# A change to a kernel

A Trainium2 kernel in raw Bass. Each change is traced through the code before it is run; then its result is given, and at the end why.

## The inputs

From the reference program:

~~~python
kernel_name = 'mk_audio_tower_d1_tok_aud1d768_r4_21a514'
~~~

The reference program's inputs, by name, type and shape:

~~~text
x: float32 [64, 4000]
L0_tok_conv_w0: float32 [128, 1, 10]
L0_tok_ln_g0: float32 [128]
L0_tok_ln_b0: float32 [128]
L0_tok_conv_w1: float32 [128, 128, 3]
L0_tok_ln_g1: float32 [128]
L0_tok_ln_b1: float32 [128]
L0_tok_conv_w2: float32 [128, 128, 3]
L0_tok_ln_g2: float32 [128]
L0_tok_ln_b2: float32 [128]
L0_tok_conv_w3: float32 [128, 128, 3]
L0_tok_ln_g3: float32 [128]
L0_tok_ln_b3: float32 [128]
L0_tok_conv_w4: float32 [128, 128, 3]
L0_tok_ln_g4: float32 [128]
L0_tok_ln_b4: float32 [128]
L0_tok_conv_w5: float32 [128, 128, 2]
L0_tok_ln_g5: float32 [128]
L0_tok_ln_b5: float32 [128]
L0_tok_conv_w6: float32 [128, 128, 2]
L0_tok_ln_g6: float32 [128]
L0_tok_ln_b6: float32 [128]
L0_tok_fln_g: float32 [128]
L0_tok_fln_b: float32 [128]
L0_tok_proj_w: float32 [128, 192]
L0_tok_proj_b: float32 [192]
L0_attn_w_qkv: float32 [576, 192]
L0_attn_w_proj: float32 [192, 192]
L0_attn_b_proj: float32 [192]
L0_ffn_router_w: float32 [192, 8]
L0_ffn_w_gate: float32 [8, 192, 192]
L0_ffn_w_up: float32 [8, 192, 192]
L0_ffn_w_down: float32 [8, 192, 192]
L0_ffn_ws_gate: float32 [192, 768]
L0_ffn_ws_up: float32 [192, 768]
L0_ffn_ws_down: float32 [768, 192]
L0_ffn_sg_w: float32 [192, 1]
L0_ffn_sg_b: float32 [1]
~~~

## The kernel

This version passes the check below. Parts that the changes do not touch are left out, as marked.

~~~python
from contextlib import ExitStack
from math import sqrt
import numpy as np
import concourse.bass as bass
from concourse import mybir
ALU = mybir.AluOpType
ACT = mybir.ActivationFunctionType
F32 = mybir.dt.float32
BF16 = mybir.dt.bfloat16
F32R = mybir.dt.float32r
I32 = mybir.dt.int32
U32 = mybir.dt.uint32
AX = mybir.AxisListType
P = 128
# ... lines 15 to 20 left out
ROUND = 2 * GROUP
# ... lines 22 to 27 left out
PARTS = 3
class Layer:
    def __init__(self, n, taps, pos, row, per_chunk, chunks, first_tap):
        self.n, self.taps, self.pos, self.row = n, taps, pos, row
        self.per_chunk = per_chunk
        self.chunks = chunks
        self.cols = per_chunk * pos
        self.w = self.cols // 4
        self.first_tap = first_tap
# ... lines 37 to 44 left out
TOK = BATCH * L6.pos
TT = TOK // P
SEQ = L6.pos
D, HEADS, DH = 192, 12, 16
KD = D // 96
LANDMARKS = 64
# ... lines 51 to 57 stand in the diff
        self.eng, self.sem, self.base, self.n = eng, sem, 0, 0
    def done(self, ins):
        ins.then_inc(self.sem, 1)
        self.n += 1
    def settle(self):
        self.eng.wait_ge(self.sem, self.base + self.n)
    def at(self, base):
# ... lines 65 to 71 left out
        steps.done(nc.vector.scalar_tensor_tensor(out=u, in0=t, scalar=-0.5, in1=y, op0=ALU.mult, op1=ALU.mult))
        steps.settle()
        steps.done(nc.vector.scalar_tensor_tensor(out=y, in0=u, scalar=1.5, in1=y, op0=ALU.add, op1=ALU.mult))
# ... lines 75 to 86 left out
    rows = lambda l, s: step("rows", l, s)
# ... lines 88 to 94 left out
    def first(batch):
        return step("first", 0, batch // GROUP, batch % GROUP)
# ... lines 97 to 172 left out
    out, bank, held = [], 0, None
# ... lines 174 to 193 left out
    def __init__(self, rounds, per):
        self.pair = AHEAD + per["pair"] * rounds
        self.conv, self.sets = per["conv"] * rounds, per["norm"] * rounds
        self.scale, self.gelu = per["scale"] * rounds, per["gelu"] * rounds
# ... lines 198 to 201 left out
def conv_tower(nc, io, res, top):
    body, per = round_plan(False)
    last, _ = round_plan(True)
    sem = lambda n: top.enter_context(nc.semaphore(n))
# ... lines 206 to 223 left out
    scaled = sem("scaled")
# ... lines 225 to 227 left out
    ident, h6, lnp = res["ident"], res["h6"], res["lnp"]
    with ExitStack() as ctx:
        sb = lambda n, s, d=F32: ctx.enter_context(nc.sbuf_tensor(n, s, d))
        ps = ctx.enter_context(nc.psum_tensor("ps", [P, 8, 512], F32))
        ypair = [ps[:, 0:2, :], ps[:, 2:4, :]]
        spread = [ps[:, 4, :], ps[:, 5, :]]
# ... lines 234 to 264 left out
        rows = sb("rows", [96, 2, 400], BF16)
# ... lines 266 to 292 left out
        def batch_taken(plan, r, o, batch, of=0):
# ... lines 294 to 320 left out
        with nc.Block() as block:
# ... lines 322 to 405 left out
                def first(b, bank):
                    for h in range(2):
                        mm = pe.matmul(ypair[bank][:, h, 0:400], w0_stack[:, :],
                                       win[:, b * POS0 + h * 400:b * POS0 + h * 400 + 400], start=True, stop=True)
                    mm.then_inc(y_ready, 1)
# ... lines 411 to 475 left out
            def _(act):
                act.wait_ge(w_in, 48)
                def first(s, p, b, pair):
                    act.wait_ge(y_ready, pair + 1)
                    act.activation(h0[:, s, p, 0:POS0].rearrange("p (h t) -> p h t", h=2), ypair[b][:, :, 0:400],
                                   ACT.Gelu, scale=lnp[:, 0:1], bias=lnp[:, 1:2]).then_inc(y_taken, 1)
# ... lines 482 to 485 left out
                def run(plan, r, o):
                    for what, l, s, p, n in plan:
                        L = LAYERS.get(l)
# ... lines 489 to 508 left out
            def _(dve):
# ... lines 510 to 580 left out
                def run(plan, r, o):
                    for what, l, s, p, n in plan:
                        L = LAYERS.get(l)
# ... lines 584 to 615 left out
                            nc.vector.tensor_tensor(h, h, spread[n["scale"] % 2][:, 0:L.cols].rearrange(
                                "p (b t) -> p b t", t=L.pos), ALU.mult).then_inc(scaled, 1)
# ... lines 618 to 620 left out
                with dve.Fori(1, ROUNDS - 1) as r:
                    steps.at(start + each * r)
                    run(body, r, Origin(r, per))
                    assert steps.n == each
# ... lines 625 to 635 stand in the diff
        at, out = 0, {}
        for i in rows:
            out[i] = slice(at, at + self.width(i))
            at += self.width(i)
        return out, at
    def by_term(self, buffers, i):
        batch = next(n for n, rows in enumerate(self.batches) if i in rows)
        places, wide = self.places(self.batches[batch])
        full = buffers[batch][:, 0:self.terms * wide].rearrange("p (k n) -> p k n", k=self.terms)[:, :, places[i]]
# ... lines 645 to 660 stand in the diff
    def after(self, *jobs, times=1):
        add = lambda f: sum(f(j) for j in jobs)
        return Before(self.jobs + len(jobs) * times, self.sums + add(lambda j: len(j.batches)) * times, self.reduced + add(lambda j: len(j.reduced)) * times,
                      self.copied + add(lambda j: j.copied()) * times, self.pooled + add(lambda j: j.pooled) * times)
# ... lines 665 to 684 left out
def attention(nc, io, res, top):
    sem = lambda n: top.enter_context(nc.semaphore(n))
# ... lines 687 to 692 left out
    qkv_copied = [sem("qkv_copied0"), sem("qkv_copied1")]
    scores_ready = sem("scores_ready")
    exp_done = sem("exp_done")
    peaks = sem("peaks")
    eye_ready = sem("eye_ready")
# ... lines 698 to 700 left out
    row_done = sem("row_done")
    copied = sem("copied")
    cubic_ready = sem("cubic_ready")
    share_ready = sem("share_ready")
# ... lines 705 to 710 stand in the diff
    ident, h6, lnp, hidden = (res[k] for k in ("ident", "h6", "lnp", "hidden"))
    pick_ready = sem("pick_ready")
    pick_copied = res["pick_copied"] = sem("pick_copied")
    with ExitStack() as ctx:
        sb = lambda n, s, d=F32: ctx.enter_context(nc.sbuf_tensor(n, s, d))
        pick_f = sb("pick_f", [EXPERTS + 1, PICK_TILES, P])
        pt = ctx.enter_context(nc.psum_tensor("pt", [P, 4, 1024], F32))
        proj_w, qkv_w, out_w, proj_b, out_b = (res[k] for k in ("proj_w", "qkv_w", "out_w", "proj_b", "out_b"))
# ... lines 719 to 722 left out
        rowt = sb("rowt", [P, 2, HL * R * DH])
        for_pe = sb("for_pe", [P, 3 * HL * R * DH])
# ... lines 725 to 740 stand in the diff
        warm = sb("a_warm", [P, 1])
# ... lines 742 to 768 stand in the diff
                    pt[odd * BATCH:(odd + 1) * BATCH, 2 + t % 2, half * 512:half * 512 + 3 * HL * DH])
        def heads_turned(positions, half):
# ... lines 771 to 773 left out
        def pooled_row(job, i):
            at = job.places(job.by_pool)[0][i].start * job.terms
            size = job.width(i) * job.terms
            return from_pool[:, at:at + size].rearrange("p (a b k) -> p a b k", a=job.first(i).shape[1], k=job.terms)
        with nc.Block() as block:
            @block.tensor
            def _(pe):
# ... lines 781 to 796 left out
                for t in range(TT):
                    for n in range(2):
                        if t >= 2:
                            pe.wait_ge(qkv_copied[n], 2 * (t - 1))
                        for k in range(KD):
                            mm = pe.matmul(pt[:, 2 + t % 2, n * 512:n * 512 + 288], xhat_t[:, k, t * P:(t + 1) * P],
                                           qkv_w[:, k, n * 288:(n + 1) * 288], start=(k == 0), stop=(k == KD - 1))
                    mm.then_inc(qkv_ready, 1)
                def sums(job, at):
# ... lines 806 to 820 stand in the diff
                    sums(closing, at_iteration(n).after(squaring))
                sums(applying, at_applying)
                pe.wait_ge(out_lanes, 1)
                for i in range(SEQ):
                    at = i % (SEQ // 2) * P
                    mm = pe.transpose(pt[0:96, i // (SEQ // 2), at:at + P], attn[:, i, :], ident[:, :])
# ... lines 827 to 829 left out
                for t in range(TT):
                    for k in range(KD):
                        mm = pe.matmul(pt[:, 2 + t // 4, (t % 4 // 2) * 512 + (t % 2) * D:(t % 4 // 2) * 512 + (t % 2) * D + D],
# ... lines 833 to 835 left out
            def _(pool):
                pool.memset(eye[:, :, :], 0.0).then_inc(eye_ready, 1)
                pool.wait_ge(eye_ready, 1)
                pool.affine_select(out=eye[:, :, :], in_=eye[:, :, :], compare_op=ALU.not_equal, fill=1.0, base=0,
                                   pattern=[[1, R], [-1, R]], channel_multiplier=0).then_inc(eye_ready, 1)
# ... lines 841 to 846 stand in the diff
                starts = [[P, PICK_TILES], [1, P]]
# ... lines 848 to 852 left out
                def multiply(job, at):
# ... lines 854 to 856 left out
                    for i in job.sum_pe_pool:
                        pool.tensor_tensor(job.by_term(sum_buffers, i), job.first(i), job.second(i),
                                           ALU.mult).then_inc(pool_multiplied, 1)
                    for i in job.by_pool:
                        pool.tensor_tensor(pooled_row(job, i), job.first(i), job.second(i), ALU.mult).then_inc(pool_multiplied, 1)
# ... lines 862 to 869 stand in the diff
                with pool.Fori(0, PINV_ITERS) as n:
                    multiply(squaring, at_iteration(n))
# ... lines 872 to 875 left out
            def _(act):
# ... lines 877 to 885 left out
                def copies(job, at):
                    def mirror(rows):
                        for i in rows:
                            if i in job.mirrors():
                                act.wait_ge(row_done, at.reduced + job.reduced.index(i) + 1)
# ... lines 891 to 918 stand in the diff
                    act.copy(*heads_turned(0, half)).then_inc(heads_ready, 1)
            @block.vector
            def _(dve):
# ... lines 922 to 942 left out
                nc.vector.tensor_copy(xhat_t[:, :, :].rearrange("p k (i b) -> p k b i", i=SEQ),
# ... lines 944 to 960 stand in the diff
                            settled = steps.base + steps.n
                        if m >= 1:
                            dve.wait_ge(a_steps, settled - (m < n))
                            nc.vector.tensor_reduce(job.out(job.by_vector[m - 1]), ready, AX.X, ALU.add).then_inc(row_done, 1)
                        ready = products
                    for m, i in enumerate(job.by_pool):
                        dve.wait_ge(pool_multiplied, at.pooled + len(job.sum_pe_pool) + m + 1)
                        nc.vector.tensor_reduce(job.out(i), pooled_row(job, i), AX.X, ALU.add).then_inc(row_done, 1)
                    dve.wait_ge(row_done, at.reduced + len(job.reduced))
                    dve.wait_ge(copied, at.copied + job.copied())
                for t in range(TT):
                    dve.wait_ge(qkv_ready, t + 1)
                    for odd in range(2):
# ... lines 974 to 980 stand in the diff
                steps.settle()
                square = [P, HL, SEQ, SEQ]
# ... lines 983 to 991 left out
                steps.done(nc.vector.reciprocal(flat(rden), flat(den)))
                steps.settle()
# ... lines 994 to 1002 stand in the diff
                steps.settle()
                steps.done(nc.vector.scalar_tensor_tensor(out=den[:, :, :], in0=smat[:, :, 1:R, 0], scalar=ROOT, in1=den[:, :, :],
# ... lines 1005 to 1009 left out
                steps.done(nc.vector.tensor_reduce(scale[:, 0:1], padsum[:, :], AX.X, ALU.max))
                steps.settle()
# ... lines 1012 to 1025 stand in the diff
                    out=heads(e1), in0=heads(e2), scalar=scale[:, 1:2],
                    in1=eye[:, :, :].rearrange("p i j -> p (i j)").unsqueeze(1).broadcast_to([P, HL, R * R]),
                    op0=ALU.mult, op1=ALU.add).then_inc(e_ready, 1)
                dve.wait_ge(e_ready, 1)
                start = steps.n
# ... lines 1031 to 1045 stand in the diff
                dve.wait_ge(turned, 4)
                steps.done(nc.vector.tensor_copy(*heads_turned(1, 0)))
# ... lines 1048 to 1053 left out
def experts(nc, io, res, top):
    sem = lambda n: top.enter_context(nc.semaphore(n))
# ... lines 1056 to 1064 left out
    iota_ready = sem("iota_ready")
    hi_ready = sem("hi_ready")
    lo_ready = sem("lo_ready")
    up_ready = sem("up_ready")
    silu_done = sem("silu_done")
    act_ready = sem("act_ready")
# ... lines 1071 to 1074 left out
    scaled = sem("f_scaled")
    act_hi = sem("act_hi")
    act_lo = sem("act_lo")
    down_in = sem("down_in")
    down_hi = sem("down_hi")
    down_lo = sem("down_lo")
    down_done = sem("down_done")
    cross_done = sem("cross_done")
    out_ready = sem("out_ready")
# ... lines 1084 to 1086 left out
    N_HID = EXPERTS * HID + SHID
    MT = N_HID // P
    ROUTED_T = EXPERTS * HID // P
    NE = EXPERTS + 1
    HALF = TOK // 2
    REST = D - P
    ident, ident_b, hidden, pick = (res[k] for k in ("ident", "ident_b", "hidden", "expert_pick"))
    gate_w, up_w, router_w, gate_b = (res[k] for k in ("gate_w", "up_w", "router_w", "gate_b"))
    with ExitStack() as ctx:
        sb = lambda n, s, d=F32: ctx.enter_context(nc.sbuf_tensor(n, s, d))
        pf = ctx.enter_context(nc.psum_tensor("pf", [P, 4, 1024], F32))
# ... lines 1098 to 1100 left out
        SPLIT = 4
        w_hi = sb("w_hi", [P, SPLIT, 2, 3, P], F32R)
# ... lines 1103 to 1116 stand in the diff
        acts = sb("acts", [P, MT, TOK])
        HIGH = 3
        high, low = sb("acts_hi", [P, HIGH, TOK], F32R), sb("acts_lo", [P, HIGH, TOK], F32R)
        w_both = sb("down_both", [P, MT, 2, D], F32R)
        w_high, w_low = w_both[:, :, 0, :], w_both[:, :, 1, :]
# ... lines 1122 to 1131 left out
        in_use = lambda v: halves(v)[:, :, 0:HALF]
        raw = pf[:, 1, 896:896 + TT * NE]
# ... lines 1134 to 1140 stand in the diff
            @block.sync
            def _(sp):
# ... lines 1143 to 1146 left out
                sp.wait_ge(out_done, 16 * TT)
            @block.gpsimd
# ... lines 1149 to 1154 stand in the diff
                    for g in range(2):
                        pool.wait_ge(hi_ready, 2 * m + g + 1)
                        rounded, left_over = w_hi[:, m % SPLIT, g, :, :], w_lo[:, m % LOWS, g, :, :]
# ... lines 1158 to 1166 stand in the diff
                    pool.wait_ge(cross_done, t + 1)
                    pool.tensor_tensor(hidden[:, t, :], hidden[:, t, :], cross[:, t, :], ALU.add).then_inc(summed, 1)
            def spread_tile(pe, tile):
                for n in range(2):
                    mm = pe.matmul(spread[:, n * 512:n * 512 + HALF], pick[:, tile, :], mix_t[:, n * HALF:(n + 1) * HALF],
# ... lines 1172 to 1174 left out
            def _(pe):
                pe.wait_ge(f_pe, 1)
                pe.wait_ge(res["pick_copied"], 4)
                for j, a in reversed(X_TILES):
                    for t in range(TT):
                        mm = pe.transpose(pf[:, j, t * P:(t + 1) * P], xhat[:, t, a:a + P], ident[:, :])
# ... lines 1181 to 1186 stand in the diff
                        for t in range(TT):
                            tokens = slice(t * P, (t + 1) * P)
                            pe.matmul(raw[:, t * NE:(t + 1) * NE], xt[:, 0, tokens], router_w[:, 0, :], start=True, stop=False)
                            mm = pe.matmul(raw[:, t * NE:(t + 1) * NE], xt[0:REST, 1, tokens], router_w[0:REST, 1, :],
# ... lines 1191 to 1194 left out
                    if m == MT - 2:
                        pe.wait_ge(mix_parts, 3)
                        for t in range(TT):
                            mm = pe.matmul(up_out(m)[0:PICK_ROWS, t * P:(t + 1) * P], parts[:, t, :], ident_b[:, :], start=True, stop=True)
                        mm.then_inc(mix_turned, 1)
                    pe.wait_ge(lo_ready, 2 * (m + 1))
                    for g, out in enumerate((gate_out(m), up_out(m))):
                        if g == 1 and m == 1:
                            pe.wait_ge(logits_ready, 1)
                        if g == 1 and m == MT - 2:
# ... lines 1205 to 1211 stand in the diff
                                               start=(j == 0), stop=(j == len(products) - 1))
                        if g == 0 and m == MT - 1:
                            pe.wait_ge(silu_done, MT - 1)
                            spread_tile(pe, 0)
# ... lines 1216 to 1241 stand in the diff
                    for g in range(2):
                        act.copy(w_hi[:, m % SPLIT, g, :, :], whole(m, g)).then_inc(hi_ready, 1)
                act.wait_ge(res["f_in"], 16 * res["f_loads"])
# ... lines 1245 to 1247 left out
                act.copy(x[1][:, :], pf[:, 1, 0:TOK]).then_inc(x_high, 1)
                act.wait_ge(f_turned, 3)
                act.copy(x[0][:, :], pf[:, 0, 0:TOK]).then_inc(x_high, 1)
                act.copy(xt[:, 0, :], pf[:, 0, 0:TOK]).then_inc(xt_ready, 1)
# ... lines 1252 to 1258 stand in the diff
                    act.activation(halves(silu[m % 2][:, :]), in_use(gate_out(m)), ACT.Silu).then_inc(silu_done, 1)
                    if m + SPLIT - 1 < MT:
                        rounded(m + SPLIT - 1)
                    if DOWN_FIRST <= m < DOWN_FIRST + DOWN_STEPS:
# ... lines 1263 to 1273 stand in the diff
            @block.vector
            def _(dve):
                steps = Steps(dve, f_steps)
                over = lambda v, n=8: v.unsqueeze(2).broadcast_to([P, TT, n])
                def gated(m):
                    dve.wait_ge(silu_done, m + 1)
# ... lines 1280 to 1286 stand in the diff
                def remainder(m):
                    dve.wait_ge(act_hi, m + 1)
                    nc.vector.tensor_tensor(low[:, m % HIGH, :], full(m), high[:, m % HIGH, :].bitcast(F32), ALU.subtract).then_inc(act_lo, 1)
# ... lines 1290 to 1319 left out
                gated(1)
# ... lines 1321 to 1327 stand in the diff
                steps.done(nc.vector.reciprocal(peak[:, :], total[:, :]))
# ... lines 1329 to 1355 left out
                dve.wait_ge(mix_turned, 1)
# ... lines 1357 to 1367 stand in the diff
                    nc.vector.tensor_tensor(hidden[:, t, :], hidden[:, t, :], sums_of(t)[:, 0:D], ALU.add).then_inc(main_added, 1)
def shared_tensors(nc, ctx):
    sb = lambda n, s, d=F32: ctx.enter_context(nc.sbuf_tensor(n, s, d))
    return {"ident": sb("ident", [P, P]), "ident_b": sb("ident_b", [P, P], BF16),
# ... lines 1372 to 1374 left out
            "attention_in": ctx.enter_context(nc.semaphore("attention_in"))}
# ... lines 1376 to 1381 left out
    sb = lambda n, s, d=F32: ctx.enter_context(nc.sbuf_tensor(n, s, d))
    N = EXPERTS * HID + SHID
    res.update(hidden=sb("hidden", [P, TT, D]), proj_b=sb("proj_b", [P, D]), out_b=sb("out_b", [P, D]),
               gate_w=sb("gate_w", [P, 3, N]), up_w=sb("up_w", [P, 3, N]),
               router_w=sb("router_w", [P, 2, EXPERTS + 1]), gate_b=sb("gate_b", [P, 1]),
               f_in=ctx.enter_context(nc.semaphore("experts_in")), f_loads=5)
# ... lines 1388 to 1399 left out
        res = shared_tensors(nc, top)
# ... lines 1401 to 1404 left out
def kernel(**a):
# ... lines 1406 to 1430 left out
    for name, x in arrays.items():
        x = np.ascontiguousarray(x)
        sent[f"in_{name}"] = x
        io[name] = nc.dram_tensor(f"in_{name}", x.shape, mybir.dt.from_np(x.dtype), kind="ExternalInput").ap()
    io["out"] = nc.dram_tensor("out_tokens", (TOK, D), F32, kind="ExternalOutput").ap()
# ... lines 1436 to 1438 left out
~~~

## The check

Each version is built for the chip and then run in the instruction-level simulator with its race detector on. The run must end, and the outputs must be finite and agree with the reference within bounds. A version can fail by a data race, a semaphore race, a deadlock, NaN or inf, wrong values, a read of memory that it has not written, or a refusal by the build. The simulator fills memory that was never written with NaN and refuses most reads of bytes that still belong to an earlier tile.

## Change 1, to the kernel above

~~~diff
--- before.py
+++ after.py
@@ -51,7 +51,7 @@
 PADS = LANDMARKS - SEQ
 PINV_ITERS = 6
 EXPERTS, HID, SHID = 8, 192, 768
-PICK_ROWS = 2 * 32 + EXPERTS + 1
+PICK_ROWS = P
 PICK_TILES = EXPERTS * HID // P + 1
 class Steps:
     def __init__(self, eng, sem):
@@ -625,11 +625,11 @@
                 steps.at(start + each * (ROUNDS - 1))
                 run(last, ROUNDS - 1, Origin(ROUNDS - 1, per))
 class RowSums:
-    def __init__(self, terms, width, sum_pe, sum_pe_pool, by_vector, by_pool, first, second, out, mirror=None):
-        self.batches = [sum_pe + sum_pe_pool] if mirror else [sum_pe, sum_pe_pool]
-        self.terms, self.width = terms, width
+    def __init__(self, terms, width, sum_pe, sum_pe_pool, by_vector, by_pool, near, first, second, out, bank=0, mirror=None):
+        self.batches = [rows for rows in (sum_pe, sum_pe_pool) if rows]
+        self.terms, self.width, self.bank = terms, width, bank
         self.sum_pe, self.sum_pe_pool, self.by_vector, self.by_pool = sum_pe, sum_pe_pool, by_vector, by_pool
-        self.first, self.second, self.out, self.mirror = first, second, out, mirror
+        self.near, self.first, self.second, self.out, self.mirror = near, first, second, out, mirror
         self.reduced = by_vector + by_pool
         self.pooled = len(sum_pe_pool) + len(by_pool)
     def places(self, rows):
@@ -645,16 +645,20 @@
         return full.rearrange("p k (a b) -> p a b k", a=self.first(i).shape[1])
     def copies(self, bank, rows):
         places, wide = self.places(rows)
+        if self.mirror:
+            last = len(rows)
+            both = bank[:, 0:wide].rearrange("p (i h j) -> p i h j", i=last, h=self.first(0).shape[1])
+            whole, below = self.mirror(None)
+            yield whole, both.rearrange("p i h j -> p h i j")
+            yield below, both[:, :, :, last:].rearrange("p i h j -> p h i j")
+            return
         for i in rows:
-            src = bank[:, places[i]].rearrange("p (a b) -> p a b", a=self.first(i).shape[1])
-            yield self.out(i), src
-            if self.mirror and self.mirror(i) is not None:
-                yield self.mirror(i)[0], src[:, :, 1:]
+            yield self.out(i), bank[:, places[i]].rearrange("p (a b) -> p a b", a=self.first(i).shape[1])
     def mirrors(self):
         return [i for i in self.reduced if self.mirror and self.mirror(i) is not None]
     def copied(self):
         batch = list(self.sum_pe) + list(self.sum_pe_pool)
-        return len(batch) + (sum(self.mirror(i) is not None for i in batch) if self.mirror else 0) + len(self.mirrors())
+        return (2 if self.mirror else len(batch)) + len(self.mirrors())
 class Before:
     def __init__(self, jobs=0, sums=0, reduced=0, copied=0, pooled=0):
         self.jobs, self.sums, self.reduced, self.copied, self.pooled = jobs, sums, reduced, copied, pooled
@@ -705,6 +709,11 @@
     e_ready = sem("e_ready")
     out_lanes = sem("out_lanes")
     heads_ready = sem("heads_ready")
+    near_ready = sem("near_ready")
+    smat_ready = sem("smat_ready")
+    norm_rows = sem("norm_rows")
+    norm_ready = sem("norm_ready")
+    scale_spread = sem("scale_spread")
     R = SEQ + 1
     HL = HEADS // 2
     ROOT = sqrt(PADS)
@@ -725,16 +734,17 @@
         norm6 = for_pe[:, 0:TOK].rearrange("p (t c) -> p t c", t=TT)
         norm6t = for_pe[:, TOK:2 * TOK]
         xhat = for_pe[:, 2 * TOK:2 * TOK + TT * D].rearrange("p (t c) -> p t c", t=TT)
-        pool_for_pe = sb("pool_for_pe", [P, 3 * HL * R * DH])
+        pool_for_pe = sb("pool_for_pe", [P, 2 * HL * R * DH])
         sum_buffers = [for_pe, pool_for_pe]
-        from_pool = sb("from_pool", [P, 2 * HL * R * DH])
+        from_pool = sb("from_pool", [P, 4 * HL * R * DH])
         scores = sb("scores", [P, HL, SEQ, SEQ])
         peak, epad, den, rden = (sb(n, [P, HL, SEQ]) for n in ("peak", "epad", "den", "rden"))
         smat = sb("smat", [P, HL, R, R])
         e1, e2, c4 = (sb(n, [P, HL, R, R]) for n in ("e1", "e2", "c4"))
         e34 = sb("e34", [P, HL, R, R])
         eye = sb("eye", [P, R, R])
-        norms, all_norms, scale = sb("norms", [P, 2]), sb("all_norms", [P, 2]), sb("scale", [P, 2])
+        norms, scale = sb("norms", [P, 2]), sb("scale", [P, 2])
+        ones, top_norms = sb("ones_row", [1, P]), sb("top_norms", [1, 3])
         padsum = sb("padsum", [P, HL])
         wv = sb("wv", [P, HL, R, DH])
         attn = sb("attn", [P, SEQ, HL * DH])
@@ -742,27 +752,51 @@
         q_l, k_l, v_l = (lanes[:, :, a, :] for a in range(3))
         LOADS = 5
         grid = lambda x: x.rearrange("p (h d) -> p h d", d=DH)
-        scoring = RowSums(DH, lambda i: HL * SEQ, [0, 1, 2], [3, 4, 5], [6, 7, 8, 9], [10, 11],
+        def near_rows(starts, per, wide, view):
+            return lambda i: view(starts[i // per][:, i % per * wide:i % per * wide + wide])
+        bank = lambda n, half=0: pt[:, n, half * 512:half * 512 + 512]
+        lane_row = lambda x: x.rearrange("p (h d) -> p h d", d=DH)
+        mat_row = lambda x: x.rearrange("p (h k) -> p h k", k=R)
+        q_near = near_rows([bank(3, 0), bank(3, 1)], 3, HL * DH, lane_row)
+        s_near = near_rows([bank(2, 0), bank(2, 1)], 4, HL * R, mat_row)
+        e_near = near_rows([bank(3, 0), bank(3, 1)], 3, HL * R, mat_row)
+        scoring = RowSums(DH, lambda i: HL * SEQ, [0, 1], [6, 7], [2, 3, 4, 5], [8, 9, 10, 11],
+                          lambda i: q_near(i).unsqueeze(2).broadcast_to([P, HL, SEQ, DH]),
                           lambda i: grid(q_l[:, i, :]).unsqueeze(2).broadcast_to([P, HL, SEQ, DH]),
                           lambda i: k_l.rearrange("p j (h d) -> p h j d", d=DH), lambda i: scores[:, :, i, :])
-        valuing = RowSums(SEQ, lambda i: HL * DH, [0, 1, 2], [3, 4, 5], [6, 7, 8, 9, 10], [11, 12],
+        valuing = RowSums(SEQ, lambda i: HL * DH, [0, 1, 2], [7, 8], [3, 4, 5, 6], [9, 10, 11, 12],
+                          lambda i: s_near(i)[:, :, 1:R].unsqueeze(2).broadcast_to([P, HL, DH, SEQ]),
                           lambda i: smat[:, :, i, 1:R].unsqueeze(2).broadcast_to([P, HL, DH, SEQ]),
                           lambda i: v_l.rearrange("p j (h d) -> p h d j", d=DH), lambda i: wv[:, :, i, :])
-        applying = RowSums(R, lambda i: HL * DH, [0, 1, 2], [3, 4, 5], [6, 7, 8, 9], [10, 11],
+        applying = RowSums(R, lambda i: HL * DH, [0, 1, 2], [6, 7], [3, 4, 5], [8, 9, 10, 11],
+                           lambda i: e_near(i).unsqueeze(2).broadcast_to([P, HL, DH, R]),
                            lambda i: e1[:, :, i + 1, :].unsqueeze(2).broadcast_to([P, HL, DH, R]),
-                           lambda i: wv[:, :, :, :].rearrange("p h k d -> p h d k"), lambda i: grid(attn[:, i, :]))
-        def product(a, b, out):
-            return RowSums(R, lambda i: HL * (R - i), [0, 1], [3], [4, 5, 6], [2, 7, 8, 9, 10, 11, 12],
-                           lambda i: a[:, :, i, :].unsqueeze(2).broadcast_to([P, HL, R - i, R]),
-                           lambda i: b[:, :, i:R, :], lambda i: out[:, :, i, i:R],
-                           lambda i: (out[:, :, i + 1:R, i], out[:, :, i, i + 1:R]) if i < R - 1 else None)
-        outer, squaring, closing = product(smat, smat, e2), product(e1, e1, e2), product(e2, c4, e1)
+                           lambda i: wv[:, :, :, :].rearrange("p h k d -> p h d k"),
+                           lambda i: grid(attn[:, i, :]))
+        FULL = 2
+        sum_near = [near_rows([bank(n)], FULL, HL * R, mat_row) for n in range(2)]
+        late_near = [near_rows([bank(2, n)], FULL, HL * R, mat_row) for n in range(2)]
+        def product(a, b, out, n, near):
+            def mirror(i):
+                if i is None:
+                    return out[:, :, 0:FULL, :], out[:, :, FULL:R, 0:FULL].rearrange("p h j i -> p h i j")
+                return (out[:, :, i + 1:R, i], out[:, :, i, i + 1:R]) if i < R - 1 else None
+            first = lambda i: 0 if i < FULL else i
+            spread = lambda x, i: x.unsqueeze(2).broadcast_to([P, HL, R - first(i), R])
+            return RowSums(R, lambda i: HL * (R - first(i)), [0, 1], [], [2, 3], [4, 5, 6, 7, 8, 9, 10, 11, 12],
+                           lambda i: spread(near(i), i), lambda i: spread(a[:, :, i, :], i),
+                           lambda i: b[:, :, first(i):R, :], lambda i: out[:, :, i, first(i):R], n, mirror)
+        after_sums = lambda n: lambda i: sum_near[1 - n](i) if i < FULL else late_near[n](i - FULL)
+        outer = product(smat, smat, e2, 0, s_near)
+        squaring = product(e1, e1, e2, 0, after_sums(0))
+        closing = product(e2, c4, e1, 1, after_sums(1))
         at_scoring = Before()
         at_valuing = at_scoring.after(scoring)
         at_outer = at_valuing.after(valuing)
         at_first = at_outer.after(outer)
         at_iteration = lambda n: at_first.after(squaring, closing, times=n)
         at_applying = at_iteration(PINV_ITERS)
+        NEAR0 = 5
         lined = lambda x: x[:, :, :, :].rearrange("p h i j -> p (h i j)")
         def to_lanes(t, odd, half):
             return (lanes[half * BATCH:(half + 1) * BATCH, 2 * t + odd, :, :].rearrange("p a c -> p (a c)"),
@@ -806,15 +840,22 @@
                     for n, rows in enumerate(job.batches):
                         if n == 0:
                             pe.wait_ge(multiplied, at.jobs + 1)
-                        if n == len(job.batches) - 1:
+                        if n == 1:
                             pe.wait_ge(pool_multiplied, at.pooled + len(job.sum_pe_pool))
                         wide = job.places(rows)[1]
                         for k in range(job.terms):
-                            mm = pe.matmul(pt[:, n, 0:wide], ident[:, :], sum_buffers[n][:, k * wide:(k + 1) * wide],
+                            mm = pe.matmul(pt[:, job.bank + n, 0:wide], ident[:, :], sum_buffers[n][:, k * wide:(k + 1) * wide],
                                            start=(k == 0), stop=(k == job.terms - 1))
                         mm.then_inc(pe_summed, 1)
                 sums(scoring, at_scoring)
+                pe.wait_ge(peaks, 2)
+                for n in range(2):
+                    mm = pe.matmul(pt[0:1, 3, n * P:(n + 1) * P], norms[:, n:n + 1], ident[:, :], start=True, stop=True)
+                mm.then_inc(norm_rows, 1)
                 sums(valuing, at_valuing)
+                pe.wait_ge(norm_ready, 1)
+                pe.wait_ge(eye_ready, 5)
+                pe.matmul(pt[:, 3, 512:513], ones[:, :], top_norms[:, 2:3], start=True, stop=True).then_inc(scale_spread, 1)
                 sums(outer, at_outer)
                 with pe.Fori(0, PINV_ITERS) as n:
                     sums(squaring, at_iteration(n))
@@ -841,6 +882,7 @@
                 pool.memset(smat[:, :, 0, :], ROOT / LANDMARKS).then_inc(eye_ready, 1)
                 pool.wait_ge(eye_ready, 3)
                 pool.memset(smat[:, :, 0, 0], PADS / LANDMARKS).then_inc(eye_ready, 1)
+                pool.memset(ones[:, :], 1.0).then_inc(eye_ready, 1)
                 pool.memset(res["expert_pick"][:, :, :], 0.0).then_inc(pick_ready, 1)
                 pool.memset(pick_f[:, :, :], 1.0).then_inc(pick_ready, 1)
                 pool.wait_ge(pick_ready, 2)
@@ -862,8 +904,7 @@
                 for half in range(2):
                     pool.wait_ge(qkv_copied[half], 2 * TT)
                 multiply(scoring, at_scoring)
-                pool.wait_ge(peaks, 2)
-                pool.partition_all_reduce(all_norms[:, :], norms[:, :], P, bass.bass_isa.ReduceOp.max).then_inc(peaks, 1)
+                pool.wait_ge(smat_ready, 1)
                 multiply(valuing, at_valuing)
                 multiply(outer, at_outer)
                 pool.wait_ge(e_ready, 1)
@@ -891,28 +932,45 @@
                                 act.copy(*job.mirror(i)).then_inc(copied, 1)
                     def batch(n, rows):
                         act.wait_ge(pe_summed, at.sums + n + 1)
-                        for to, src in job.copies(pt[:, n, :], rows):
+                        for to, src in job.copies(pt[:, job.bank + n, :], rows):
                             act.copy(to, src).then_inc(copied, 1)
-                    mirror(job.by_vector[:2])
-                    if len(job.batches) == 2:
-                        batch(0, job.sum_pe)
-                    mirror(job.by_vector[2:])
-                    mirror(job.by_pool[:-3])
-                    batch(len(job.batches) - 1, job.batches[-1])
-                    mirror(job.by_pool[-3:])
+                    mirror(job.by_vector)
+                    mirror(job.by_pool[:-4])
+                    for n, rows in enumerate(job.batches):
+                        batch(n, rows)
+                    mirror(job.by_pool[-4:])
+                def bring(banks, rows, count, src):
+                    for m, to in enumerate(banks):
+                        n = min(rows, count - m * rows)
+                        act.copy(to[:, 0:n * HL * src.shape[3]].rearrange("p (r h k) -> p r h k", r=n, h=HL),
+                                 src[:, :, m * rows:m * rows + n, :].rearrange("p h r k -> p r h k")).then_inc(near_ready, 1)
+                def bring_rows(n, x, at):
+                    act.wait_ge(row_done, at.reduced)
+                    act.wait_ge(copied, at.copied)
+                    bring([bank(2, n)], FULL, FULL, x[:, :, FULL:2 * FULL, :])
+                act.wait_ge(qkv_copied[0], 2 * TT)
+                act.wait_ge(qkv_copied[1], 2 * TT)
+                bring([bank(3, 0), bank(3, 1)], 3, 6, q_l.rearrange("p r (h k) -> p h r k", k=DH))
                 copies(scoring, at_scoring)
                 act.wait_ge(scores_ready, 1)
                 act.activation(scores[:, :, :, :], scores[:, :, :, :], ACT.Exp, scale=DH ** -0.5).then_inc(exp_done, 1)
                 act.activation(epad[:, :, :], peak[:, :, :], ACT.Exp, scale=-(DH ** -0.5)).then_inc(exp_done, 1)
+                act.wait_ge(smat_ready, 1)
+                act.wait_ge(eye_ready, 4)
+                bring([bank(2, 0), bank(2, 1)], 4, 7, smat)
                 copies(valuing, at_valuing)
                 copies(outer, at_outer)
                 act.wait_ge(e_ready, 1)
+                bring([bank(1)], FULL, FULL, e1)
                 with act.Fori(0, PINV_ITERS) as n:
-                    act.wait_ge(row_done, at_iteration(n).reduced)
-                    act.wait_ge(copied, at_iteration(n).copied)
+                    bring_rows(0, e1, at_iteration(n))
                     act.activation(lined(e34), lined(e1), ACT.Copy, scale=0.75).then_inc(share_ready, 1)
                     copies(squaring, at_iteration(n))
+                    bring_rows(1, e2, at_iteration(n).after(squaring))
                     copies(closing, at_iteration(n).after(squaring))
+                act.wait_ge(row_done, at_applying.reduced)
+                act.wait_ge(copied, at_applying.copied)
+                bring([bank(3, 0), bank(3, 1)], 3, 6, e1[:, :, 1:R, :])
                 copies(applying, at_applying)
                 act.wait_ge(turned, 4)
                 for half in range(2):
@@ -944,17 +1002,20 @@
                                       pt[0:96, 0:2, 0:TOK].rearrange("p k (b i) -> p k b i", i=SEQ)).then_inc(to_pe, 1)
                 steps.done(nc.vector.tensor_tensor(hidden[:, :, :], hidden[:, :, :], out_b[:, :].unsqueeze(1)
                                                    .broadcast_to([P, TT, D]), ALU.add))
-                def sums(job, at):
+                def sums(job, at, near, late_near=None):
+                    dve.wait_ge(near_ready, near)
                     for i in job.sum_pe:
-                        ins = nc.vector.tensor_tensor(job.by_term(sum_buffers, i), job.first(i), job.second(i), ALU.mult)
+                        ins = nc.vector.tensor_tensor(job.by_term(sum_buffers, i), job.near(i), job.second(i), ALU.mult)
                     ins.then_inc(multiplied, 1)
+                    if late_near is not None:
+                        dve.wait_ge(near_ready, late_near)
                     n = len(job.by_vector)
                     for m in range(n + 1):
                         if m < n:
                             i = job.by_vector[m]
                             if m >= 2:
                                 dve.wait_ge(row_done, at.reduced + m - 1)
-                            row = job.first(i), job.second(i)
+                            row = job.near(i), job.second(i)
                             products = rowt[:, m % 2, 0:job.width(i) * job.terms].rearrange(
                                 "p (a b k) -> p a b k", a=row[0].shape[1], k=job.terms)
                             steps.done(nc.vector.tensor_tensor(products, *row, ALU.mult))
@@ -974,7 +1035,7 @@
                         nc.vector.tensor_copy(*to_lanes(t, odd, 1)).then_inc(qkv_copied[1], 1)
                 for half in range(2):
                     dve.wait_ge(qkv_copied[half], 2 * TT)
-                sums(scoring, at_scoring)
+                sums(scoring, at_scoring, 2)
                 steps.done(nc.vector.tensor_reduce(peak[:, :, :], scores[:, :, :, :], AX.X, ALU.max))
                 steps.settle()
                 steps.done(nc.vector.tensor_scalar(peak[:, :, :], peak[:, :, :], 0.0, None, ALU.max))
@@ -994,9 +1055,10 @@
                 dve.wait_ge(eye_ready, 4)
                 real = smat[:, :, 1:R, 1:R]
                 steps.done(nc.vector.tensor_tensor(real, scores[:, :, :, :], rden[:, :, :].unsqueeze(3).broadcast_to(square), ALU.mult))
-                steps.done(nc.vector.scalar_tensor_tensor(out=smat[:, :, 1:R, 0], in0=epad[:, :, :], scalar=ROOT, in1=rden[:, :, :],
-                                                          op0=ALU.mult, op1=ALU.mult))
-                steps.settle()
+                nc.vector.scalar_tensor_tensor(out=smat[:, :, 1:R, 0], in0=epad[:, :, :], scalar=ROOT, in1=rden[:, :, :],
+                                               op0=ALU.mult, op1=ALU.mult).then_inc(smat_ready, 1)
+                steps.settle()
+                dve.wait_ge(smat_ready, 1)
                 steps.done(nc.vector.tensor_reduce(den[:, :, :], real, AX.X, ALU.add))
                 steps.done(nc.vector.tensor_reduce(peak[:, :, :], real.rearrange("p h i j -> p h j i"), AX.X, ALU.add))
                 steps.done(nc.vector.tensor_reduce(padsum[:, :], smat[:, :, 1:R, 0], AX.X, ALU.add))
@@ -1012,14 +1074,18 @@
                 nc.vector.tensor_scalar(norms[:, 0:1], norms[:, 0:1], 1.0, None, ALU.max).then_inc(peaks, 1)
                 nc.vector.tensor_scalar(norms[:, 1:2], norms[:, 1:2], scale[:, 0:1], PADS / LANDMARKS,
                                         ALU.max, ALU.add).then_inc(peaks, 1)
-                sums(valuing, at_valuing)
-                sums(outer, at_outer)
-                dve.wait_ge(peaks, 3)
-                steps.done(nc.vector.tensor_tensor(scale[:, 0:1], all_norms[:, 0:1], all_norms[:, 1:2], ALU.mult))
-                steps.settle()
-                steps.done(nc.vector.reciprocal(scale[:, 1:2], scale[:, 0:1]))
-                steps.settle()
-                steps.done(nc.vector.tensor_scalar(scale[:, 1:2], scale[:, 1:2], -1.0, None, ALU.mult))
+                sums(valuing, at_valuing, 4)
+                dve.wait_ge(norm_rows, 1)
+                steps.done(nc.vector.tensor_reduce(top_norms[:, 0:2], pt[0:1, 3, 0:2 * P].rearrange("p (n c) -> p n c", n=2), AX.X, ALU.max))
+                steps.settle()
+                steps.done(nc.vector.tensor_tensor(top_norms[:, 0:1], top_norms[:, 0:1], top_norms[:, 1:2], ALU.mult))
+                steps.settle()
+                steps.done(nc.vector.reciprocal(top_norms[:, 1:2], top_norms[:, 0:1]))
+                steps.settle()
+                nc.vector.tensor_scalar(top_norms[:, 2:3], top_norms[:, 1:2], -1.0, None, ALU.mult).then_inc(norm_ready, 1)
+                sums(outer, at_outer, 4)
+                dve.wait_ge(scale_spread, 1)
+                steps.done(nc.vector.tensor_copy(scale[:, 1:2], pt[:, 3, 512:513]))
                 steps.settle()
                 heads = lambda x: x[:, :, :, :].rearrange("p h i j -> p h (i j)")
                 nc.vector.scalar_tensor_tensor(
@@ -1031,15 +1097,15 @@
                 each = len(squaring.by_vector) + len(closing.by_vector)
                 with dve.Fori(0, PINV_ITERS) as n:
                     steps.at(start + each * n)
-                    sums(squaring, at_iteration(n))
+                    sums(squaring, at_iteration(n), NEAR0 + 2 * n, NEAR0 + 2 * n + 1)
                     dve.wait_ge(share_ready, n + 1)
                     nc.vector.scalar_tensor_tensor(out=lined(c4), in0=lined(e2), scalar=0.25, in1=lined(e34),
                                                    op0=ALU.mult, op1=ALU.add).then_inc(cubic_ready, 1)
                     dve.wait_ge(cubic_ready, n + 1)
-                    sums(closing, at_iteration(n).after(squaring))
+                    sums(closing, at_iteration(n).after(squaring), NEAR0 + 2 * n + 1, NEAR0 + 2 * n + 2)
                     assert steps.n == each
                 steps.at(start + each * PINV_ITERS)
-                sums(applying, at_applying)
+                sums(applying, at_applying, NEAR0 + 2 * PINV_ITERS + 2)
                 nc.vector.tensor_tensor(attn[:, :, :].rearrange("p i (h d) -> p i h d", d=DH),
                                         wv[:, :, 1:R, :].rearrange("p h i d -> p i h d"),
                                         attn[:, :, :].rearrange("p i (h d) -> p i h d", d=DH), ALU.subtract).then_inc(out_lanes, 1)
@@ -1103,14 +1169,14 @@
         LOWS = 3
         w_lo = sb("w_lo", [P, LOWS, 2, 2, P], F32R)
         whole = lambda m, g: (gate_w, up_w)[g][:, :, m * P:(m + 1) * P]
-        logit, prob = sb("logit", [P, TT, NE]), sb("prob", [P, TT, NE])
+        logit, prob, left = (res["out_b"][:, n * TT * NE:(n + 1) * TT * NE].rearrange("p (t e) -> p t e", t=TT) for n in range(3))
         top = sb("top", [P, TT, 8])
         where = sb("where", [P, TT, 8], U32)
         wheref = sb("wheref", [P, TT, 8])
         iota_i, iota_f = sb("iota_i", [P, 8], I32), sb("iota_f", [P, 8])
         one, two = sb("one", [P, TT, 8]), sb("two", [P, TT, 8])
         peak, total = sb("f_peak", [P, TT]), sb("f_total", [P, TT])
-        mix, left = sb("mix", [P, TT, NE]), sb("mix_left", [P, TT, NE])
+        mix = sb("mix", [P, TT, NE])
         parts = sb("mix_parts_b", [P, TT, PICK_ROWS], BF16)
         mix_t = sb("mix_t", [PICK_ROWS, TOK], BF16)
         silu = [sb("silu", [P, TOK]), res["h6"]]
@@ -1134,7 +1200,7 @@
         spread = pf[:, 2, :]
         sums_of = lambda t: (pf[:, 3, :], pf[:, 0, :], pf[:, 1, :])[t // 2][:, t % 2 * 512:t % 2 * 512 + 2 * D]
         full = lambda m: acts[:, m, :]
-        DOWN_FIRST, DOWN_STEPS = 5, 6
+        DOWN_FIRST, DOWN_STEPS = 3, 6
         DOWN_EACH = MT // DOWN_STEPS
         down_part = lambda n: slice(n * DOWN_EACH, (n + 1) * DOWN_EACH)
         with nc.Block() as block:
@@ -1149,6 +1215,7 @@
             def _(pool):
                 pool.iota(iota_i[:, :], pattern=[[1, 8]], base=0, channel_multiplier=0).then_inc(iota_ready, 1)
                 pool.memset(parts[:, :, :], 0.0).then_inc(iota_ready, 1)
+                pool.memset(w_lo[:, :, :, 1, :].bitcast(F32), 0.0).then_inc(iota_ready, 1)
                 for m in range(MT):
                     if m >= LOWS:
                         pool.wait_ge(up_ready, m - LOWS + 1)
@@ -1158,9 +1225,10 @@
                         pool.tensor_tensor(left_over[:, 0, :], whole(m, g)[:, 0, :], rounded[:, 0, :].bitcast(F32), ALU.subtract)
                         pool.tensor_tensor(left_over[0:REST, 1, :], whole(m, g)[0:REST, 1, :], rounded[0:REST, 1, :].bitcast(F32),
                                            ALU.subtract).then_inc(lo_ready, 1)
-                    if DOWN_FIRST <= m < DOWN_FIRST + DOWN_STEPS:
-                        tiles = down_part(m - DOWN_FIRST)
-                        pool.wait_ge(down_hi, m - DOWN_FIRST + 1)
+                    if DOWN_FIRST + SPLIT - 1 <= m < DOWN_FIRST + SPLIT - 1 + DOWN_STEPS:
+                        n = m - DOWN_FIRST - SPLIT + 1
+                        tiles = down_part(n)
+                        pool.wait_ge(down_hi, n + 1)
                         pool.tensor_tensor(w_low[:, tiles, :], down_w[:, tiles, :], w_high[:, tiles, :].bitcast(F32),
                                            ALU.subtract).then_inc(down_lo, 1)
                 for t in range(TT):
@@ -1181,6 +1249,7 @@
                     mm.then_inc(f_turned, 1)
                 pe.wait_ge(x_high, 2)
                 pe.wait_ge(x_ready, 2)
+                pe.wait_ge(iota_ready, 3)
                 for m in range(MT):
                     if m == 1:
                         pe.wait_ge(xt_ready, 2)
@@ -1205,7 +1274,7 @@
                             pe.wait_ge(mix_copied, 1)
                         hi, lo = w_hi[:, m % SPLIT, g, :, :], w_lo[:, m % LOWS, g, :, :]
                         products = [(hi[:, 0, :], x[0]), (hi[:, 1, :], x[1]), (hi[:, 2, :], x[2]), (lo[:, 0, :], x[0]),
-                                    (lo[0:REST, 1, :], x[1][0:REST, :])]
+                                    (lo[:, 1, :], x[1])]
                         for n in range(2):
                             for j, (w, moving) in enumerate(products):
                                 mm = pe.matmul(out[:, n * 512:n * 512 + HALF], w, moving[:, n * HALF:(n + 1) * HALF],
@@ -1216,26 +1285,30 @@
                     mm.then_inc(up_ready, 1)
                 pe.wait_ge(scaled, 1)
                 spread_tile(pe, 1)
-                pe.wait_ge(act_ready, MT)
                 pe.wait_ge(down_lo, DOWN_STEPS)
-                for m in range(MT):
-                    if 2 <= m + 2 <= ROUTED_T:
+                def spread_after(m):
+                    if m + 2 <= ROUTED_T:
                         pe.wait_ge(scaled, m + 2)
                         spread_tile(pe, m + 2)
+                for m in range(MT):
+                    if m > 0:
+                        spread_after(m)
                     pe.wait_ge(act_lo, m + 1)
-                    stationary = lambda v, t: v[:, t * P:(t + 1) * P]
                     hi, lo = high[:, m % HIGH, :], low[:, m % HIGH, :]
+                    for t in range(TT):
+                        if m == 0 and t == 2:
+                            pe.wait_ge(silu_done, MT)
+                        if m == 0 and t == 4:
+                            pe.wait_ge(act_ready, MT)
+                        out, tokens = sums_of(t), slice(t * P, (t + 1) * P)
+                        pe.matmul(out, hi[:, tokens], w_both[:, m, :, :].rearrange("p a n -> p (a n)"), start=(m == 0), stop=False)
+                        mm = pe.matmul(out[:, 0:D], lo[:, tokens], w_high[:, m, :], start=False, stop=(m == MT - 1))
+                        if m == MT - 1:
+                            mm.then_inc(out_ready, 1)
                     if m < MT - 1:
-                        for t in range(TT):
-                            out = sums_of(t)
-                            pe.matmul(out, stationary(hi, t), w_both[:, m, :, :].rearrange("p a n -> p (a n)"), start=(m == 0), stop=False)
-                            mm = pe.matmul(out[:, 0:D], stationary(lo, t), w_high[:, m, :], start=False, stop=False)
                         mm.then_inc(down_done, 1)
-                    else:
-                        for t in range(TT):
-                            out = sums_of(t)
-                            pe.matmul(out, stationary(hi, t), w_both[:, m, :, :].rearrange("p a n -> p (a n)"), start=False, stop=False)
-                            pe.matmul(out[:, 0:D], stationary(lo, t), w_high[:, m, :], start=False, stop=True).then_inc(out_ready, 1)
+                    if m == 0:
+                        spread_after(m)
             @block.scalar
             def _(act):
                 def rounded(m):
@@ -1252,7 +1325,14 @@
                 act.copy(xt[0:REST, 1, :], pf[0:REST, 1, 0:TOK]).then_inc(xt_ready, 1)
                 act.wait_ge(logits_ready, 1)
                 act.activation(prob[:, :, :], logit[:, :, :], ACT.Exp).then_inc(f_exp, 1)
+                def round_acts(m):
+                    act.wait_ge(scaled, m + 1)
+                    if m >= HIGH:
+                        act.wait_ge(down_done, m - HIGH + 1)
+                    act.copy(high[:, m % HIGH, :], full(m)).then_inc(act_hi, 1)
                 for m in range(MT):
+                    if m == MT - 1:
+                        round_acts(0)
                     act.wait_ge(up_ready, m + 1)
                     if m >= 2:
                         act.wait_ge(act_ready, m - 1)
@@ -1263,11 +1343,8 @@
                         tiles = down_part(m - DOWN_FIRST)
                         act.wait_ge(down_in, 16)
                         act.copy(w_high[:, tiles, :], down_w[:, tiles, :]).then_inc(down_hi, 1)
-                for m in range(MT):
-                    act.wait_ge(scaled, m + 1)
-                    if m >= HIGH:
-                        act.wait_ge(down_done, m - HIGH + 1)
-                    act.copy(high[:, m % HIGH, :], full(m)).then_inc(act_hi, 1)
+                for m in range(1, MT):
+                    round_acts(m)
                 for t in range(TT):
                     act.wait_ge(main_added, t + 1)
                     act.copy(cross[:, t, :], sums_of(t)[:, D:2 * D]).then_inc(cross_done, 1)
@@ -1280,7 +1357,7 @@
                     if m == DOWN_AT:
                         dve.wait_ge(down_lo, DOWN_STEPS)
                     nc.vector.tensor_tensor(halves(full(m)), halves(silu[m % 2][:, :]), in_use(up_out(m)), ALU.mult).then_inc(act_ready, 1)
-                def shared_out(m):
+                def weighted(m):
                     dve.wait_ge(act_ready, m + 1)
                     dve.wait_ge(spread_ready, min(m, ROUTED_T) + 1)
                     nc.vector.tensor_tensor(halves(full(m)), halves(full(m)), in_use(spread), ALU.mult).then_inc(scaled, 1)
@@ -1321,7 +1398,7 @@
                 for t in range(TT):
                     steps.done(nc.vector.max_index(where[:, t, :], top[:, t, :], prob[:, t, 0:EXPERTS]))
                 steps.done(nc.vector.tensor_tensor(total[:, :], top[:, :, 0], top[:, :, 1], ALU.add))
-                dve.wait_ge(iota_ready, 2)
+                dve.wait_ge(iota_ready, 3)
                 steps.done(nc.vector.tensor_copy(iota_f[:, :], iota_i[:, :]))
                 steps.settle()
                 steps.done(nc.vector.tensor_copy(wheref[:, :, :], where[:, :, :]))
@@ -1357,11 +1434,13 @@
                 nc.vector.tensor_copy(mix_t[:, :], up_out(MT - 2)[0:PICK_ROWS, 0:TOK]).then_inc(mix_copied, 1)
                 gated(MT - 3)
                 gated(MT - 2)
-                shared_out(0)
+                weighted(0)
+                remainder(0)
+                weighted(1)
                 gated(MT - 1)
-                remainder(0)
                 for m in range(1, MT):
-                    shared_out(m)
+                    if m + 1 < MT:
+                        weighted(m + 1)
                     remainder(m)
                 for t in range(TT):
                     dve.wait_ge(out_ready, t + 1)
~~~

### Trace

1. Hunks in order.
- `PICK_ROWS` 73 to 128: resizes `parts`, `mix_t`, the mix transposes.
- `RowSums`: gains `near` and `bank`, drops empty batches. `copies` and `copied` are rewritten for mirrored jobs.
- Attention: five new semaphores; `pool_for_pe` 3 to 2 rows, `from_pool` 2 to 4; `ones`, `top_norms`; near copies in `pt` banks; new row splits.
- PE: `job.bank + n`, norm transposes, scale spread.
- Pool: fifth `eye_ready`; the all-reduce goes.
- ACT: `bring`, `bring_rows`, mirror order.
- DVE: `near` waits, `smat_ready`, norm chain.
- Experts: `logit`, `prob`, `left` in `out_b`; `w_lo` memset; full-height low product; down rounding earlier; `weighted` one ahead; PE down loop reordered.

2. Sizes: SEQ=12, R=13, HL=6, DH=16. `for_pe` holds 3·1248=3744 words. Scoring needs 2·72·16=2304, valuing 3·96·12=3456, applying 3·96·13=3744, a product 2·78·13=2028. `pool_for_pe` holds 2496; the largest use is 2·96·13=2496. `from_pool` holds 4992; applying needs 4·1248=4992, and a product's rows 4..12 need 6·45·13=3510. `rowt` holds 1248 per slot; row 2 needs 6·11·13=858. All fit, two of them exactly.

3. Do the row splits cover everything? Scoring has {0,1},{6,7},{2..5},{8..11}: 12 rows. Valuing has {0,1,2},{7,8},{3..6},{9..12}: 13. Applying has {0,1,2},{6,7},{3,4,5},{8..11}: 12. A product has {0,1},{2,3},{4..12}: 13. The near readers are rows 0-5, 0-6, 0-5 and 0-3, matching `bring` counts 6, 7, 6 and the pairs.

4. `copied` for a product: `batch` yields `whole` and `below`, 2. `mirrors()` is rows 2..11, ten. ACT issues rows 2,3, then 4..8, then the batch, then 9..11: 12 increments against 2+10. `whole` covers rows 0,1; `below` covers rows 2..12, columns 0,1. Row i's reduce covers columns i..12 and its mirror covers column i below. No element is missed or written twice. `both[:, :, :, last:]` has 11 columns, the extent of `FULL:R`.

5. Sum counts: a product now has one batch, and `Before.after` adds `len(j.batches)`=1. PE issues one `pe_summed`; ACT waits for `at.sums + 1`. Batch 0 waits for `multiplied` only, correct because the Pool no longer contributes sum rows there. `pooled` is 9, and DVE waits `at.pooled + 0 + m + 1`.

6. `near_ready` by hand: q gives 2, smat 4, e1 into bank 1 gives 5. Trip n adds one before squaring (6+2n) and one before closing (7+2n). DVE waits 5+2n and 6+2n, then 6+2n and 7+2n. At n=0: 5, 6, 6, 7. At n=3: 11, 12, 12, 13. At n=5: 15, 16, 16, 17. Applying waits 5+12+2=19, and ACT reaches 17+2=19.

7. Which data do these banks hold? Squaring reads `sum_near[1]`, where closing's PE sum left e1 rows 0,1 in (i h j) order, which is what `near_rows` with 78 columns takes; trip 0 uses ACT's copy. Closing reads `sum_near[0]`, with e2 rows 0,1. `late_near[0]` and `late_near[1]` are rows 2,3 from `x[:, :, FULL:2 * FULL, :]`, indexed `i-FULL`. Values agree.

8. Could two engines meet in one bank? `pt[:, n, 0:512]` and `[512:1024]` are different 2 KiB banks, and the Trainium skill's PSUM page makes even two readers on one bank a collision. In squaring DVE reads (1,0), then (2,0), while PE writes (0,0) and ACT reads (0,0). In closing DVE reads (0,0), then (2,1), while PE and ACT use (1,0). DVE leaves a job only after `dve.wait_ge(copied, at.copied + job.copied())`, so ACT's reads of the bank DVE turns to are over. `bring_rows` waits for `row_done` and `copied` of the preceding job, so DVE's last use of (2,0) or (2,1) is complete.

9. Bank 3: q rows enter after both `qkv_copied` waits. PE writes norm rows into (3,0) after `peaks`≥2, which DVE reaches after scoring. The scale goes to (3,1), read after `scale_spread`. ACT refills both after `row_done` at applying, itself past `e_ready`. Two `start=True` matmuls in (3,0) clear bits only and use different columns.

10. Norm chain: `norms[:, n:n+1]` against `ident` gives [1,128] rows; DVE reduces [1,2,128] to [1,2]. `ones` [1,128] against [1,1] gives [128,1]. `ones` is covered by `eye_ready`≥5: four earlier increments plus this one. PE waits `norm_ready` before outer; DVE raises it before `sums(outer, ...)`, so no cycle. The removed `peaks`≥3 wait has lost its producer together with it.

11. `smat_ready` is raised on the column-0 write, the later of two DVE writes. DVE afterwards only reads smat. ACT also waits `eye_ready`≥4 for row 0. Pool rows 4 and up do not need row 0. Each new DVE product has one PSUM input and one SBUF input, which is legal.

12. `each`=2+2=4; the loop body has four `steps.done` calls, since `c4` uses another semaphore. The assertion holds.

13. Experts: `logit`, `prob`, `left` take 3·54=162 of `out_b`'s 192 columns. `out_b` is read only by the earlier attention stage among printed lines. `parts` is zeroed before the wider transpose. `expert_pick`'s height is in unseen lines.

14. `w_lo[:, :, :, 1, :]` is zeroed by the Pool, then rows 0..63 are rewritten at m=0 with no wait on `iota_ready`. Is that write-after-write ordered? Same queue, same partitions: the GPSIMD page says core k starts N+1 after its share of N, and warns only for partitions of a different core. So each core orders it. PE waits `iota_ready`≥3 before reading the zero rows. Whether the detector wants a semaphore for this pair the Trainium skill does not say; this stays the least certain place. Rows 64..127 add 0 times `x[1]`, wholly written by `act.copy(x[1][:, :], ...)`.

15. Tail, MT=18. ACT at m=17 runs `round_acts(0)`, needing `scaled`≥1. DVE gives it after `gated(16)` (`silu_done` 17, met) and `spread_ready` 1, issued by PE at m=17, g=0. `remainder(0)` gets `act_hi` 1. `weighted(1)` needs tile 1, which PE issues after `scaled`≥1, before its wait for `act_ready`≥18. Then `gated(17)` can finish, and PE's t=4 wait is met. PE m=0 then spreads tile 2 after `scaled` 2. In the middle, `weighted(3)` needs tile 3, sent at PE m=1 after `scaled` 3. `round_acts(3)` needs `down_done` 1. Last spread: m=10, tile 12. No cycle.

16. PE's t=0,1 write `pf[:, 3]` before `act_ready`≥18. `up_out`'s definition is unseen, but the `logits_ready` wait at m=1 fits odd tiles using `pf[:, 1]`, where `raw` lies; the last tile is odd. `act_lo`≥1 follows `gated(16)`. The t=2 and t=4 waits cover gate and up.

17. Down rounding: ACT at m=3..8, Pool at m=6..11, waiting `down_hi` n+1. Pool m=11 needs `hi_ready` 24, made at ACT m=8. The `DOWN_AT` value is unseen; only a very early one would block.

18. Weighing: no certain fault was found. The possible ones are the unsemaphored `w_lo` rewrite, the unseen space total and the unseen `expert_pick` lines. The riskiest new access is DVE reading PE's sums in banks 0 and 1, closed by the `copied` wait at the end of `sums`. The forecast is a pass.

Verdict before the run: it passes the check (chance of passing: 66 in 100).

### Result

The version failed with a data race.

~~~text
RaceCondition: Single-core race (core 0)
WRITE(w_lo) without proper synchronization with prior op WRITE(w_lo) which is Pool instruction #171, but this WRITE is only synchronized with Pool instructions through #168.
Prior Instruction I-5190 :  PL Memset out=[dt.float32@w_lo_set+128:[[1536, 128], [256, 6], [1, 128]]] mode=Const constant=0  update:S[iota_ready]++1
Current Instruction I-5193 :  PL TensorTensor out=[dt.float32r@w_lo_set+128:[[1536, 64], [1, 128]]] in=[dt.float32@gate_w_set+2304:[[6912, 64], [1, 128]], dt.float32@w_hi_set+128:[[3072, 64], [1, 128]]] op=AluOpType.subtract  update:S[lo_ready]++1
~~~

## Trying a fix

Step 14 named this pair. Pool #171 (I-5190) is the `w_lo` zeroing; I-5193 is the m=0 write of `left_over[0:REST, 1, :]`. Its Pool knowledge ends at #168, so the detector does want a semaphore. The wait must precede the loop, covering every rewritten slot.

~~~diff
--- before.py
+++ after.py
@@ -1217,4 +1217,5 @@
                 pool.memset(parts[:, :, :], 0.0).then_inc(iota_ready, 1)
                 pool.memset(w_lo[:, :, :, 1, :].bitcast(F32), 0.0).then_inc(iota_ready, 1)
+                pool.wait_ge(iota_ready, 3)
                 for m in range(MT):
                     if m >= LOWS:
~~~

The three Pool instructions before the wait raise `iota_ready` to 3 without needing another engine, so the wait cannot block for good, and every later `left_over` write in all three slots is ordered after the zeroing. No count or buffer changes. PE and DVE keep their waits for 3. What remains is a second fault hidden behind this stop, in the reordered tail, the unseen `DOWN_AT` or the height of `expert_pick`; a pass is more likely. Chance of passing: 80 in 100.

The patched version passed the check.

The run confirms that `pool.wait_ge(iota_ready, 3)` removes the reported race and that no further fault stops the check; the patched version was not run on a chip. It orders the reported pair by a real wait: Pool's subtracts now wait for the iota and both memsets. "The wait must precede the loop" is too strict: inside it, before the first `left_over[0:REST, 1, :]` write, would also do. No other printed place needs mending.

## Why change 1 failed

The deciding rule comes from the message: the detector does not take Pool program order as ordering two overlapping writes. The loop's only wait before that write is on `hi_ready`, which follows ACT's work and not the memset. Before the change no printed line zeroed `w_lo`, and of its second half PE read only `lo[0:REST, 1, :]`, so no such pair existed.

On a chip, both operands start at partition 0, so each 16-partition group has the same Q7 core in both instructions. The Trainium skill's GPSIMD page says a core starts N+1 when it finishes its share of N, and warns of a different core's partitions. By that page only the checker objects, so page and message differ. No chip run was made.

The trace in hindsight. Step 14 found the exact pair, with "no wait on `iota_ready`", and answered for the chip with "So each core orders it". It left open whether the detector wants a semaphore and called the pair "the least certain place"; the check runs that detector, and the step did not look for what the kernel does at such pairs. Step 18 went wrong: it kept the pair as merely possible, named DVE's reads of PE's sums as the riskiest new access, and forecast a pass.

The printed code showed the convention. `pool.wait_ge(eye_ready, 3)` stands between the memset of `smat[:, :, 0, :]` and the memset of `smat[:, :, 0, 0]`: two Pool writes, same start partition, overlapping bytes, a wait between. `pool.wait_ge(eye_ready, 1)` likewise separates the memset of `eye` from its `affine_select`. PE and DVE received a wait for `iota_ready` 3; the Pool itself did not.

Step 2's "two of them exactly" is too low: applying fills `for_pe` (3744), `pool_for_pe` (2496), `from_pool` (4992) and a `rowt` slot (96·13=1248) exactly. That slip did not cause the failure. The other doubts of steps 13 and 18, the space total and `expert_pick`, did not stop the patched version, which passed.

To carry over. When a change adds a Pool write over bytes that a later Pool instruction writes too, in whole or in part, look for a wait or an explicit drain between the two: a Pool wait on the first write's semaphore, or on one that is raised after that write is known to be done, or a drain of the Pool. The same core serving both may settle the chip, but this race detector still asks for a wait or an explicit drain.
